# A change to a kernel

A Trainium2 kernel in Tile for eight cores. Each change is traced through the code before it is run; then its result is given, and at the end why.

## The inputs

From the reference program:

~~~python
kernel_name = 'mk_perceiver_d1_seqx_r2_65d08a'
~~~

The reference program's inputs, by name, type and shape, before any split over the cores:

~~~text
x: bfloat16 [16, 64, 512]
ctx_1024: bfloat16 [16, 1601, 512]
L0_xattn_Wq: bfloat16 [512, 512]
L0_xattn_bq: bfloat16 [512]
L0_xattn_Wk: bfloat16 [512, 512]
L0_xattn_bk: bfloat16 [512]
L0_xattn_Wv: bfloat16 [512, 512]
L0_xattn_bv: bfloat16 [512]
L0_attn_Wq: bfloat16 [64, 512]
L0_attn_Wk: bfloat16 [64, 512]
L0_attn_Wphi: bfloat16 [64]
L0_attn_Wy_w: bfloat16 [512, 512]
L0_attn_Wy_b: bfloat16 [512]
L0_attn_We_w: bfloat16 [512, 64]
L0_attn_We_b: bfloat16 [512]
L0_ffn_gate_weight: bfloat16 [8, 512]
L0_ffn_e_score_correction_bias: bfloat16 [8]
L0_ffn_gate_proj: bfloat16 [8, 256, 512]
L0_ffn_up_proj: bfloat16 [8, 256, 512]
L0_ffn_down_proj: bfloat16 [8, 512, 256]
~~~

## The kernel

This version passes the check below.

~~~python
import concourse.bass as bass
import concourse.tile as tile
from concourse import mybir
from concourse.kernels.custom_comms.mesh import tile_mesh_allgather_device
from concourse.libnrt import PhysicalAddress, get_dma_mask_from_physical, logical_to_physical_core_id
from concourse.masks import make_identity
F32 = mybir.dt.float32
BF = mybir.dt.bfloat16
HF = mybir.dt.float16
ACT = mybir.ActivationFunctionType
ALU = mybir.AluOpType
AX = mybir.AxisListType
CORES = ("core_a", "core_b", "hbm")
T = 1601
NC_FULL = 12
TAIL = T - NC_FULL * 128
def input_shard_spec():
    return {
        "x": (CORES, None, None),
        "ctx_1024": (CORES, None, None),
        "L0_ffn_gate_proj": (CORES, None, None),
        "L0_ffn_up_proj": (CORES, None, None),
        "L0_ffn_down_proj": (CORES, None, None),
    }
def kernel(tc, ins, outs):
    nc = tc.nc
    out = outs[0]
    RG = [list(range(8))]
    with tc.sbuf_pool(name="sb", bufs=1) as sb:
        def st(shape, dt, name):
            return sb.tile(shape, dt, name=name)
        s1_cm = tc.sbuf_pool(name="s1", bufs=1)
        s1 = s1_cm.__enter__()
        def st1(shape, dt, name):
            return s1.tile(shape, dt, name=name)
        ident = st([128, 128], BF, "ident")
        identf = st([128, 128], F32, "identf")
        make_identity(nc, ident[:])
        make_identity(nc, identf[:])
        identh = st([128, 128], HF, "identh")
        nc.vector.tensor_copy(out=identh[:], in_=ident[:])
        epsr = st([128, 1], F32, "epsr")
        nc.vector.memset(epsr[:], 1e-8)
        neps = st([128, 1], F32, "neps")
        nc.vector.memset(neps[:], -1e-4)
        mhalf = st([128, 1], F32, "mhalf")
        nc.vector.memset(mhalf[:], -0.5)
        lneps = st([128, 1], F32, "lneps")
        nc.vector.memset(lneps[:], 1e-5)
        ones = st([128, 128], BF, "ones")
        nc.vector.memset(ones[:], 1.0)
        wsrc = st([128, 512], BF, "wsrc")
        nc.vector.memset(wsrc[:], 0.0)
        bqp = st([128, 512], BF, "bqp")
        nc.vector.memset(bqp[:], 0.0)
        bvp = st([128, 512], BF, "bvp")
        nc.vector.memset(bvp[:], 0.0)
        bya = st([128, 512], BF, "bya")
        nc.vector.memset(bya[:], 0.0)
        wph2 = st([128, 2], BF, "wph2")
        nc.vector.memset(wph2[:], 0.0)
        x_sb = st([128, 512], BF, "x_sb")
        nc.sync.dma_start(out=x_sb[:], in_=ins["x"].rearrange("b s d -> (b s) d"))
        nc.scalar.dma_start(out=bqp[0:1, :], in_=ins["L0_xattn_bq"][None, :])
        wqT = st1([128, 4, 512], BF, "wqT")
        nc.sync.dma_start_transpose(out=wqT[:], in_=ins["L0_xattn_Wq"][:, :])
        wg = st([128, 2, 512], BF, "wg")
        nc.sync.dma_start(out=wg[:], in_=ins["L0_ffn_gate_proj"][0].rearrange("(c p) d -> p c d", p=128))
        wu = st([128, 2, 512], BF, "wu")
        nc.sync.dma_start(out=wu[:], in_=ins["L0_ffn_up_proj"][0].rearrange("(c p) d -> p c d", p=128))
        wk = st1([128, 4, 512], BF, "wk")
        nc.sync.dma_start(out=wk[:], in_=ins["L0_xattn_Wk"].rearrange("(c p) d -> p c d", p=128))
        ctx = [st1([128, 13, 512], BF, f"ctx{b}") for b in range(2)]
        cin = ins["ctx_1024"]
        def load_ctx(g):
            for b in range(2):
                nc.sync.dma_start(
                    out=ctx[b][:, 4 * g : 4 * g + 4, :],
                    in_=cin[b, 0:1536, :].rearrange("(p c) d -> p c d", c=12)[:, 4 * g : 4 * g + 4, :],
                )
        load_ctx(0)
        load_ctx(1)
        wd = st([128, 4, 256], BF, "wd")
        nc.sync.dma_start(out=wd[:], in_=ins["L0_ffn_down_proj"][0].rearrange("(c p) d -> p c d", p=128))
        load_ctx(2)
        for b in range(2):
            nc.sync.dma_start(out=ctx[b][0:TAIL, 12, :], in_=cin[b, 1536:T, :])
        gw = st([8, 512], BF, "gw")
        ebias = st([128, 8], BF, "ebias")
        nc.sync.dma_start(out=bvp[0:1, :], in_=ins["L0_xattn_bv"][None, :])
        nc.sync.dma_start(out=bya[0:1, :], in_=ins["L0_attn_Wy_b"][None, :])
        nc.sync.dma_start(out=bya[1:2, :], in_=ins["L0_attn_We_b"][None, :])
        for b in range(2):
            nc.sync.dma_start(out=wph2[64 * b : 64 * b + 64, b : b + 1], in_=ins["L0_attn_Wphi"][:, None])
        nc.sync.dma_start(out=gw[:], in_=ins["L0_ffn_gate_weight"][:, :])
        nc.sync.dma_start(out=ebias[:], in_=ins["L0_ffn_e_score_correction_bias"][None, :].broadcast_to([128, 8]))
        wvT = st1([128, 4, 512], BF, "wvT")
        nc.sync.dma_start_transpose(out=wvT[:], in_=ins["L0_xattn_Wv"][:, :])
        wa = st([128, 512], BF, "wa")
        nc.sync.dma_start(out=wa[0:64, :], in_=ins["L0_attn_Wq"][:, :])
        nc.sync.dma_start(out=wa[64:128, :], in_=ins["L0_attn_Wk"][:, :])
        wy = st([128, 4, 512], BF, "wy")
        nc.sync.dma_start(out=wy[:], in_=ins["L0_attn_Wy_w"].rearrange("(c p) d -> p c d", p=128))
        we = st([128, 4, 64], BF, "we")
        nc.sync.dma_start(out=we[:], in_=ins["L0_attn_We_w"].rearrange("(c p) d -> p c d", p=128))
        def act_copy(out, in_):
            nc.scalar.activation(out=out, in_=in_, func=ACT.Copy)
        dve_copy = nc.vector.tensor_copy
        ENG = mybir.EngineType
        def split(src, hi, lo):
            act_copy(hi, src)
            nc.vector.tensor_tensor(out=lo, in0=src, in1=hi, op=ALU.subtract)
        def k4(ap):
            return ap.rearrange("p (k t) -> p k t", k=4)
        ps_cm = tc.psum_pool(name="ps", bufs=2)
        ps = ps_cm.__enter__()
        def tr_tile(dt=BF):
            return ps.tile([128, 1024], dt, name="tr", tag="tr", bufs=3)
        def mm_tile():
            return ps.tile([128, 512], F32, name="mm", tag="mm", bufs=2)
        def warm(p, n):
            for _ in range(n):
                nc.tensor.matmul(p[:], lhsT=wsrc[:, 0:128], rhs=wsrc[:], start=True, stop=True)
        def warm_mm(n):
            warm(mm_tile(), n)
        def warm_tr(n):
            if n:
                warm(ps.tile([128, 512], F32, name="trw", tag="tr", bufs=3), n)
        def tr_half(w, wT, kk, cp):
            p = tr_tile()
            for k in range(2):
                for c in range(4):
                    o = k * 512 + c * 128
                    nc.tensor.transpose(p[:, o : o + 128], w[:, c, 128 * (2 * kk + k) : 128 * (2 * kk + k) + 128], ident[:])
            cp(out=wT[:, 2 * kk : 2 * kk + 2, :], in_=p[:].rearrange("p (k e) -> p k e", k=2))
        sched_cm = tc.manual_schedule(engines={ENG.PE, ENG.Activation, ENG.DVE})
        sched_cm.__enter__()
        wps = mm_tile()
        warm(wps, 8)
        xn = st1([128, 512], F32, "xn")
        st1_ = st([128, 6], F32, "st1_")
        mv1 = st([128, 2], F32, "mv1")
        rs1 = st([128, 1], F32, "rs1")
        nc.vector.bn_stats(out=st1_[:], in_=x_sb[:])
        nc.vector.bn_aggr(out=mv1[:], in_=st1_[:])
        nc.vector.tensor_scalar(out=rs1[:], in0=mv1[:, 1:2], scalar1=1e-5, scalar2=None, op0=ALU.add)
        nc.gpsimd.tensor_tensor(out=rs1[:], in0=rs1[:], in1=mhalf[:], op=ALU.pow)
        sel = st([128, 64, 64], HF, "sel")
        nc.gpsimd.tensor_copy(out=sel[0:64], in_=identh[0:64, 0:64].unsqueeze(2).broadcast_to([64, 64, 64]))
        nc.gpsimd.tensor_copy(out=sel[64:128], in_=identh[64:128, 64:128].unsqueeze(1).broadcast_to([64, 64, 64]))
        wT = st([128, 3072], BF, "wT")
        wAll = st([128, 8, 3072], BF, "wAll")
        def expert_tr(w, o0, nk, nc_, cp):
            p = tr_tile()
            for k in range(nk):
                for c in range(nc_):
                    o = (k * nc_ + c) * 128
                    nc.tensor.transpose(p[:, o : o + 128], w[:, c, 128 * k : 128 * k + 128], ident[:])
            cp(out=wT[:, o0 : o0 + 1024], in_=p[:])
        nc.vector.tensor_scalar(out=xn[:], in0=x_sb[:], scalar1=mv1[:, 0:1], scalar2=rs1[:], op0=ALU.subtract, op1=ALU.mult)
        xnTh = st([128, 4, 128], HF, "xnTh")
        xnTl = st([128, 4, 128], HF, "xnTl")
        p = mm_tile()
        for k in range(4):
            nc.tensor.transpose(p[:, 128 * k : 128 * k + 128], xn[:, 128 * k : 128 * k + 128], identf[:])
        split(k4(p[:]), xnTh[:], xnTl[:])
        expert_tr(wg, 0, 4, 2, act_copy)
        expert_tr(wu, 1024, 4, 2, dve_copy)
        qTh = st([128, 4, 128], BF, "qTh")
        qTl = st([128, 4, 128], BF, "qTl")
        p = mm_tile()
        for e in range(4):
            o = p[:, 128 * e : 128 * e + 128]
            for n, s in enumerate((xnTh, xnTl)):
                for k in range(4):
                    nc.tensor.matmul(o, lhsT=wqT[:, k, 128 * e : 128 * e + 128], rhs=s[:, k, :], start=(n == 0 and k == 0), stop=False)
            nc.tensor.matmul(o, lhsT=bqp[:, 128 * e : 128 * e + 128], rhs=ones[:], start=False, stop=True)
        split(k4(p[:]), qTh[:], qTl[:])
        ctxT = [st1([128, 4, T], BF, f"ctxT{b}") for b in range(2)]
        def ctx_tr(b, c, cp):
            p = tr_tile()
            for k in range(4):
                for ci in range(2):
                    o = k * 256 + ci * 128
                    nc.tensor.transpose(p[:, o : o + 128], ctx[b][:, c + ci, 128 * k : 128 * k + 128], ident[:])
            cp(out=ctxT[b][:, :, 128 * c : 128 * c + 256], in_=k4(p[:]))
        def tail_tr(b, cp):
            p = tr_tile()
            for k in range(4):
                nc.tensor.transpose(p[:, 128 * k : 128 * k + TAIL], ctx[b][0:TAIL, 12, 128 * k : 128 * k + 128], ident[0:TAIL, 0:TAIL])
            cp(out=ctxT[b][:, :, 1536:T], in_=k4(p[:, 0:512])[:, :, 0:TAIL])
        P = st1([128, T], HF, "P")
        PT = st1([128, 13, 128], HF, "PT")
        nmt = st([128, 4], F32, "nmt")
        nm1 = st([128, 1], F32, "nm1")
        nm2 = st([128, 1], F32, "nm2")
        nm = st([128, 1], F32, "nm")
        corr = st([128, 1], F32, "corr")
        tot = st([128, 2], F32, "tot")
        sums = st([128, 4], F32, "sums")
        rsum = st([128, 1], F32, "rsum")
        crs = st([128, 1], F32, "crs")
        a1 = st1([128, 512], F32, "a1")
        att = st1([128, 512], HF, "att")
        attTh = st1([128, 4, 128], HF, "attTh")
        x1 = st([128, 512], F32, "x1")
        waT = st([128, 4, 128], BF, "waT")
        wyT = st([128, 4, 512], BF, "wyT")
        weT = st([128, 512], BF, "weT")
        gwT = st([128, 4, 8], BF, "gwT")
        psS_cm = tc.psum_pool(name="psS", bufs=1)
        psS = psS_cm.__enter__()
        def s_tile():
            return psS.tile([128, 512], F32, name="S", tag="S", bufs=3)
        qkh = st([128, 4, 128], BF, "qkh")
        qkl = st([128, 4, 128], BF, "qkl")
        def width(n):
            return 512 if n < 3 else TAIL
        def scores(n):
            S = s_tile()
            w = width(n)
            for m, s in enumerate((qkh, qkl)):
                for k in range(4):
                    for b in range(2):
                        nc.tensor.matmul(
                            S[64 * b : 64 * b + 64, 0:w],
                            lhsT=s[:, k, 64 * b : 64 * b + 64],
                            rhs=ctxT[b][:, k, 512 * n : 512 * n + w],
                            start=(m == 0 and k == 0), stop=(m == 1 and k == 3),
                        )
            return S
        def maxes(S, n):
            nc.vector.tensor_reduce(out=nmt[:, n : n + 1], in_=S[:, 0 : width(n)], axis=AX.X, op=ALU.max, negate=True)
        def exps(S, n, bias):
            nc.scalar.activation(out=P[:, 512 * n : 512 * n + width(n)], in_=S[:, 0 : width(n)], func=ACT.Exp, bias=bias, accum_out=sums[:, n : n + 1])
        def pts(n, cp):
            p = tr_tile(HF)
            if n < 3:
                for c in range(4):
                    nc.tensor.transpose(p[:, 128 * c : 128 * c + 128], P[:, 512 * n + 128 * c : 512 * n + 128 * c + 128], identh[:])
                cp(out=PT[:, 4 * n : 4 * n + 4, :], in_=k4(p[:, 0:512]))
            else:
                nc.tensor.transpose(p[0:TAIL, 0:128], P[:, 1536:T], identh[:])
                cp(out=PT[0:TAIL, 12, :], in_=p[0:TAIL, 0:128])
        def avs(av, c0, c1, first, last):
            for c in range(c0, c1):
                w = 128 if c < 12 else TAIL
                for b in range(2):
                    nc.tensor.matmul(av[64 * b : 64 * b + 64, :], lhsT=PT[0:w, c, 64 * b : 64 * b + 64], rhs=ctx[b][0:w, c, :], start=(first and c == c0), stop=(last and c == c1 - 1))
        ctx_tr(0, 0, act_copy)
        ctx_tr(0, 2, dve_copy)
        p = mm_tile()
        for d in range(4):
            o = p[:, 128 * d : 128 * d + 128]
            for n, s in enumerate((qTh, qTl)):
                for e in range(4):
                    nc.tensor.matmul(o, lhsT=wk[:, e, 128 * d : 128 * d + 128], rhs=s[:, e, :], start=(n == 0 and e == 0), stop=(n == 1 and e == 3))
        split(k4(p[:]), qkh[:], qkl[:])
        ctx_tr(1, 0, act_copy)
        ctx_tr(1, 2, dve_copy)
        ctx_tr(0, 4, act_copy)
        S0 = scores(0)
        ctx_tr(0, 6, dve_copy)
        ctx_tr(1, 4, act_copy)
        ctx_tr(1, 6, dve_copy)
        maxes(S0, 0)
        S1 = scores(1)
        maxes(S1, 1)
        nc.vector.tensor_tensor(out=nm1[:], in0=nmt[:, 0:1], in1=nmt[:, 1:2], op=ALU.min)
        expert_tr(wd, 2048, 2, 4, act_copy)
        tile_mesh_allgather_device(tc, wAll[:], wT[:], "R p f -> S p R f", replica_groups=RG)
        exps(S0, 0, nm1[:])
        ctx_tr(0, 8, dve_copy)
        ctx_tr(1, 8, dve_copy)
        exps(S1, 1, nm1[:])
        ctx_tr(0, 10, dve_copy)
        ctx_tr(1, 10, act_copy)
        pts(0, dve_copy)
        pts(1, dve_copy)
        S2 = scores(2)
        tail_tr(0, act_copy)
        tail_tr(1, act_copy)
        maxes(S2, 2)
        S3 = scores(3)
        av1 = mm_tile()
        avs(av1, 0, 8, True, True)
        maxes(S3, 3)
        nc.vector.tensor_tensor(out=nm2[:], in0=nm1[:], in1=nmt[:, 2:3], op=ALU.min)
        nc.vector.tensor_tensor(out=nm[:], in0=nm2[:], in1=nmt[:, 3:4], op=ALU.min)
        exps(S2, 2, nm[:])
        exps(S3, 3, nm[:])
        nc.scalar.activation(out=corr[:], in_=nm1[:], func=ACT.Exp, scale=-1.0, bias=nm[:])
        nc.vector.tensor_reduce(out=tot[:], in_=sums[:].rearrange("p (h n) -> p h n", h=2), axis=AX.X, op=ALU.add)
        nc.vector.scalar_tensor_tensor(out=rsum[:], in0=tot[:, 0:1], scalar=corr[:], in1=tot[:, 1:2], op0=ALU.mult, op1=ALU.add)
        nc.vector.reciprocal(out=rsum[:], in_=rsum[:])
        nc.vector.tensor_tensor(out=crs[:], in0=rsum[:], in1=corr[:], op=ALU.mult)
        pts(2, act_copy)
        pts(3, dve_copy)
        nc.scalar.activation(out=a1[:], in_=av1[:], func=ACT.Copy, scale=crs[:])
        x1p = [s_tile(), s_tile()]
        for h in range(2):
            cs_ = slice(256 * h, 256 * h + 256)
            nc.tensor.matmul(x1p[h][:, 0:256], lhsT=ident[:], rhs=x_sb[:, cs_], start=True, stop=False)
            nc.tensor.matmul(x1p[h][:, 0:256], lhsT=ones[:], rhs=bvp[:, cs_], start=False, stop=False)
        av2 = mm_tile()
        avs(av2, 8, 13, True, True)
        p2 = tr_tile(HF)
        def wy_tr(p, kk):
            for k in range(2):
                for c in range(4):
                    o = k * 512 + c * 128
                    nc.tensor.transpose(p[:, o : o + 128], wy[:, c, 128 * (2 * kk + k) : 128 * (2 * kk + k) + 128], ident[:])
        def wy_copy(p, kk, cp):
            cp(out=wyT[:, 2 * kk : 2 * kk + 2, :], in_=p[:].rearrange("p (k e) -> p k e", k=2))
        for h in range(2):
            cs_ = slice(256 * h, 256 * h + 256)
            nc.vector.scalar_tensor_tensor(out=att[:, cs_], in0=av2[:, cs_], scalar=rsum[:], in1=a1[:, cs_], op0=ALU.mult, op1=ALU.add)
            for k in (2 * h, 2 * h + 1):
                nc.tensor.transpose(p2[:, 128 * k : 128 * k + 128], att[:, 128 * k : 128 * k + 128], identh[:])
        p = tr_tile()
        for k in range(4):
            nc.tensor.transpose(p[:, 128 * k : 128 * k + 128], wa[:, 128 * k : 128 * k + 128], ident[:])
        for h in range(2):
            cs_ = slice(256 * h, 256 * h + 256)
            dve_copy(out=attTh[:, 2 * h : 2 * h + 2, :], in_=p2[:, cs_].rearrange("p (k t) -> p k t", k=2))
        dve_copy(out=waT[:], in_=k4(p[:, 0:512]))
        dum = st([128, 1], F32, "dum")
        nc.scalar.activation(out=dum[:], in_=epsr[:], func=ACT.Sqrt)
        st2 = st([128, 2, 6], F32, "st2")
        mv2 = st([128, 2], F32, "mv2")
        rs2 = st([128, 1], F32, "rs2")
        for h in range(2):
            cs_ = slice(256 * h, 256 * h + 256)
            for k in range(4):
                nc.tensor.matmul(x1p[h][:, 0:256], lhsT=attTh[:, k, :], rhs=wvT[:, k, cs_], start=False, stop=(k == 3))
        for h in range(2):
            nc.vector.bn_stats(out=st2[:, h, :], in_=x1p[h][:, 0:256])
            act_copy(x1[:, 256 * h : 256 * h + 256], x1p[h][:, 0:256])
        nc.vector.bn_aggr(out=mv2[:], in_=st2[:])
        nc.scalar.activation(out=rs2[:], in_=mv2[:, 1:2], func=ACT.Sqrt, bias=lneps[:])
        nc.vector.reciprocal(out=rs2[:], in_=rs2[:])
        n2 = st([128, 512], HF, "n2")
        n2Th = st([128, 4, 128], HF, "n2Th")
        pwy0 = tr_tile()
        wy_tr(pwy0, 0)
        wy_copy(pwy0, 0, act_copy)
        pwy1 = tr_tile()
        wy_tr(pwy1, 1)
        pwe = tr_tile()
        for b in range(2):
            for c in range(4):
                nc.tensor.transpose(pwe[64 * b : 64 * b + 64, 128 * c : 128 * c + 128], we[:, c, :], ident[:])
        p = mm_tile()
        warm(p, 2)
        p2 = ps.tile([128, 1024], HF, name="n2t", tag="mm", bufs=2)
        for h in range(2):
            cs_ = slice(256 * h, 256 * h + 256)
            nc.vector.tensor_scalar(out=n2[:, cs_], in0=x1[:, cs_], scalar1=mv2[:, 0:1], scalar2=rs2[:], op0=ALU.subtract, op1=ALU.mult)
            for k in (2 * h, 2 * h + 1):
                nc.tensor.transpose(p2[:, 128 * k : 128 * k + 128], n2[:, 128 * k : 128 * k + 128], identh[:])
        for h in range(2):
            cs_ = slice(256 * h, 256 * h + 256)
            dve_copy(out=n2Th[:, 2 * h : 2 * h + 2, :], in_=p2[:, cs_].rearrange("p (k t) -> p k t", k=2))
        wy_copy(pwy1, 1, act_copy)
        act_copy(weT[:], pwe[:, 0:512])
        warm(p, 2)
        psS_cm.__exit__(None, None, None)
        s1_cm.__exit__(None, None, None)
        s2_cm = tc.sbuf_pool(name="s2", bufs=1, reuse_waits="tile")
        s2_ = s2_cm.__enter__()
        def s2p(shape, dt, name):
            return s2_.tile(shape, dt, name=name)
        ps2_cm = tc.psum_pool(name="ps2", bufs=1, reuse_waits="tile")
        ps2 = ps2_cm.__enter__()
        def z_tile():
            return ps2.tile([128, 512], F32, name="zp", tag="zp", bufs=2)
        qkp = mm_tile()
        for k in range(4):
            for b in range(2):
                for w in range(2):
                    nc.tensor.matmul(
                        qkp[64 * w : 64 * w + 64, 64 * b : 64 * b + 64],
                        lhsT=n2Th[:, k, 64 * b : 64 * b + 64], rhs=waT[:, k, 64 * w : 64 * w + 64],
                        start=(k == 0 and b == 0), stop=(k == 3 and b == 1))
        qk2h = st([128, 128], HF, "qk2h")
        nc.vector.tensor_copy(out=qk2h[:], in_=qkp[:, 0:128])
        warm(p, 2)
        Z = s2p([128, 64, 64], HF, "Z")
        E = s2p([128, 64, 64], HF, "E")
        ET = s2p([128, 32, 128], HF, "ET")
        R = st([128, 32, 2, 2], HF, "R")
        sT = st([128, 64], F32, "sT")
        nmx = st([64, 2], F32, "nmx")
        ex = st([64, 128], F32, "ex")
        den = st([64, 2], F32, "den")
        pn = st([64, 128], HF, "pn")
        vy = [st([128, 512], HF, f"vy{b}") for b in range(2)]
        Ewh = st([128, 2, 64], HF, "Ewh")
        for t in (R, Ewh):
            nc.gpsimd.memset(t[:], 0.0)
        x2 = st([128, 512], F32, "x2")
        every = [s2p([128, 8, 256], BF, f"every{h}") for h in range(2)]
        for h in range(2):
            nc.gpsimd.memset(every[h][:], 0.0)
        spb = ps2.tile([128, 512], F32, name="sps")
        sps = spb[:, 0:64]
        selv = sel[:].rearrange("p i j -> p (i j)")
        Zv = Z[:].rearrange("p i j -> p (i j)")
        Ev = E[:].rearrange("p i j -> p (i j)")
        def z(ch):
            zp = z_tile()
            for b in range(2):
                nc.tensor.matmul(zp[64 * b : 64 * b + 64, :], lhsT=qk2h[:, 64 * b : 64 * b + 64], rhs=selv[:, 512 * ch : 512 * ch + 512], start=True, stop=True)
            nc.vector.tensor_scalar(out=Zv[:, 512 * ch : 512 * ch + 512], in0=zp[:], scalar1=0.0, scalar2=None, op0=ALU.max)
        def sq(c0, c1):
            nc.scalar.activation(out=Ev[:, 512 * c0 : 512 * c1], in_=Zv[:, 512 * c0 : 512 * c1], func=ACT.Sqrt, bias=epsr[:])
        def s_mms(ch):
            for ip in range(4 * ch, 4 * ch + 4):
                nc.tensor.matmul(sps[:, 2 * ip : 2 * ip + 2], lhsT=Ev[:, 128 * ip : 128 * ip + 128], rhs=wph2[:], start=True, stop=True)
        def e_trs(p, ch):
            for ip in range(4 * ch, 4 * ch + 4):
                o = 128 * (ip % 8)
                nc.tensor.transpose(p[:, o : o + 128], Ev[:, 128 * ip : 128 * ip + 128], identh[:])
        def et_copy(p, pr, cp):
            cp(out=ET[:, 8 * pr : 8 * pr + 8, :], in_=p[:].rearrange("p (i t) -> p i t", i=8))
        vps = {}
        def vy_mms(b, ks):
            if b not in vps:
                vps[b] = mm_tile()
                for d in range(2):
                    nc.tensor.matmul(vps[b][64 * d : 64 * d + 64, :], lhsT=ones[:, 0:64], rhs=bya[:], start=True, stop=False)
            for k in ks:
                for d in range(2):
                    nc.tensor.matmul(vps[b][64 * d : 64 * d + 64, :], lhsT=n2Th[:, k, 64 * b : 64 * b + 64], rhs=wyT[:, k, :], start=False, stop=(k == 3))
        z(0)
        sq(0, 1)
        z(1)
        sq(1, 2)
        vy_mms(0, (0, 1))
        z(2)
        vy_mms(0, (2,))
        z(3)
        vy_mms(0, (3,))
        sq(2, 4)
        z(4)
        s_mms(0)
        s_mms(1)
        e0 = tr_tile(HF)
        e_trs(e0, 0)
        e_trs(e0, 1)
        z(5)
        sq(4, 6)
        z(6)
        vy_mms(1, (0, 1))
        z(7)
        sq(6, 8)
        et_copy(e0, 0, dve_copy)
        s_mms(2)
        s_mms(3)
        e1 = tr_tile(HF)
        e_trs(e1, 2)
        e_trs(e1, 3)
        vy_mms(1, (2, 3))
        s_mms(4)
        s_mms(5)
        e2 = tr_tile(HF)
        e_trs(e2, 4)
        e_trs(e2, 5)
        et_copy(e1, 1, dve_copy)
        s_mms(6)
        s_mms(7)
        dve_copy(out=sT[:], in_=sps)
        nc.scalar.activation(out=dum[:], in_=epsr[:], func=ACT.Exp)
        e3 = tr_tile(HF)
        e_trs(e3, 6)
        e_trs(e3, 7)
        p = spb[:, 256:384]
        nc.tensor.transpose(p[0:64, 0:128], sT[:], identf[:])
        nc.vector.tensor_reduce(out=nmx[:], in_=p[0:64, 0:128].rearrange("p (h j) -> p h j", h=2), axis=AX.X, op=ALU.max, negate=True)
        for h in range(2):
            nc.scalar.activation(out=ex[:, 64 * h : 64 * h + 64], in_=p[0:64, 64 * h : 64 * h + 64], func=ACT.Exp, bias=nmx[:, h : h + 1], accum_out=den[:, h : h + 1])
        x2p = [z_tile(), z_tile()]
        for h in range(2):
            nc.tensor.matmul(x2p[h][:, 0:256], lhsT=identf[:], rhs=x1[:, 256 * h : 256 * h + 256], start=True, stop=False)
        et_copy(e2, 2, dve_copy)
        for h in range(2):
            nc.vector.tensor_scalar(out=den[:, h : h + 1], in0=den[:, h : h + 1], scalar1=1e-9, scalar2=None, op0=ALU.add)
            nc.vector.reciprocal(out=den[:, h : h + 1], in_=den[:, h : h + 1])
            nc.vector.tensor_scalar(out=pn[:, 64 * h : 64 * h + 64], in0=ex[:, 64 * h : 64 * h + 64], scalar1=den[:, h : h + 1], scalar2=None, op0=ALU.mult)
        et_copy(e3, 3, act_copy)
        act_copy(vy[0][:], vps[0][:])
        act_copy(vy[1][:], vps[1][:])
        p = tr_tile(HF)
        nc.tensor.transpose(p[:, 0:64], pn[:], identh[0:64, 0:64])
        pv = p[:, 0:64].rearrange("p (i b) -> p i b", b=2)
        dve_copy(out=R[0:64, :, 0, :], in_=pv[0:64])
        dve_copy(out=R[64:128, :, 1, :], in_=pv[64:128])
        ewp = ps.tile([128, 64, 2], F32, name="ewp", tag="mm", bufs=2)
        for ip in range(32):
            nc.tensor.matmul(
                ewp[:, 2 * ip : 2 * ip + 2, :], lhsT=ET[:, ip, :],
                rhs=R[:, ip, :, :].rearrange("p h b -> p (h b)"), start=True, stop=True)
        nc.vector.tensor_scalar(out=Ewh[0:64, 0, :], in0=ewp[0:64, :, 0], scalar1=-1e-4, scalar2=None, op0=ALU.add)
        nc.scalar.activation(out=Ewh[64:128, 1, :], in_=ewp[64:128, :, 1], func=ACT.Identity, bias=neps[64:128, :])
        for h in range(2):
            for b in range(2):
                nc.tensor.matmul(x2p[h][64 * b : 64 * b + 64, 0:256], lhsT=R[:].rearrange("p i h b -> p (i h) b")[:, :, b], rhs=vy[b][:, 256 * h : 256 * h + 256], start=False, stop=False)
        for h in range(2):
            for b in range(2):
                cs_ = slice(256 * h, 256 * h + 256)
                nc.tensor.matmul(x2p[h][64 * b : 64 * b + 64, 0:256], lhsT=Ewh[:, b, :], rhs=weT[:, cs_], start=False, stop=True)
        st3 = st([128, 2, 6], F32, "st3")
        mv3 = st([128, 2], F32, "mv3")
        rs3 = st([128, 1], F32, "rs3")
        for h in range(2):
            nc.vector.bn_stats(out=st3[:, h, :], in_=x2p[h][:, 0:256])
            act_copy(x2[:, 256 * h : 256 * h + 256], x2p[h][:, 0:256])
        nc.vector.bn_aggr(out=mv3[:], in_=st3[:])
        nc.vector.tensor_scalar(out=rs3[:], in0=mv3[:, 1:2], scalar1=1e-5, scalar2=None, op0=ALU.add)
        nc.gpsimd.tensor_tensor(out=rs3[:], in0=rs3[:], in1=mhalf[:], op=ALU.pow)
        p = tr_tile()
        for k in range(4):
            nc.tensor.transpose(p[:, 8 * k : 8 * k + 8], gw[:, 128 * k : 128 * k + 128], ident[0:8, 0:8])
        act_copy(gwT[:], p[:, 0:32].rearrange("p (k t) -> p k t", k=4))
        warm_tr(4)
        n3 = s2p([128, 512], F32, "n3")
        n3Th = s2p([128, 4, 128], HF, "n3Th")
        n3Tl = s2p([128, 4, 128], HF, "n3Tl")
        pn3 = [mm_tile(), ps.tile([128, 512], F32, name="trn", tag="tr", bufs=3)]
        for h in range(2):
            cs_ = slice(256 * h, 256 * h + 256)
            nc.vector.tensor_scalar(out=n3[:, cs_], in0=x2[:, cs_], scalar1=mv3[:, 0:1], scalar2=rs3[:], op0=ALU.subtract, op1=ALU.mult)
            for k in range(2):
                kk = 2 * h + k
                nc.tensor.transpose(pn3[h][:, 128 * k : 128 * k + 128], n3[:, 128 * kk : 128 * kk + 128], identf[:])
            act_copy(n3Th[:, 2 * h : 2 * h + 2, :], pn3[h][:, 0:256].rearrange("p (k t) -> p k t", k=2))
        for h in range(2):
            nc.vector.tensor_tensor(out=n3Tl[:, 2 * h : 2 * h + 2, :], in0=pn3[h][:, 0:256].rearrange("p (k t) -> p k t", k=2), in1=n3Th[:, 2 * h : 2 * h + 2, :], op=ALU.subtract)
        ps2_cm.__exit__(None, None, None)
        ps_cm.__exit__(None, None, None)
        ps3_cm = tc.psum_pool(name="ps3", bufs=2, reuse_waits="tile")
        ps3 = ps3_cm.__enter__()
        def mm_tile():
            return ps3.tile([128, 512], F32, name="mm3", tag="mm3")
        def gate_up(g, n):
            pp = ps3.tile([128, 512], F32, name=("pg", "pu")[n], tag=("pg", "pu")[n], bufs=(2, 3)[n])
            for e in range(2):
                for c in range(2):
                    o = e * 256 + c * 128
                    for k in range(4):
                        b0 = 1024 * n + 256 * k + 128 * c
                        nc.tensor.matmul(pp[:, o : o + 128], lhsT=wAll[:, 2 * g + e, b0 : b0 + 128], rhs=n3Th[:, k, :], start=(k == 0), stop=(k == 3))
            return pp
        def v4(ap):
            return ap.rearrange("p (e c t) -> p e c t", e=2, c=2)
        def h_tiles():
            return [s2_.tile([128, 512], BF, name=nm_, tag=nm_, bufs=4) for nm_ in ("sl", "uc", "hT")]
        def cb(g):
            return comb[:, 2 * g : 2 * g + 2, :].unsqueeze(2).broadcast_to([128, 2, 2, 128])
        sg = st([128, 8], F32, "sg")
        ch = st([128, 8], F32, "ch")
        gs = st([128, 8], F32, "gs")
        top = st([128, 8], F32, "top")
        t1 = st([128, 8], F32, "t1")
        t2 = st([128, 8], F32, "t2")
        tmp = st([128, 8], F32, "tmp")
        cw = st([128, 8], F32, "cw")
        cs = st([128, 1], F32, "cs")
        cwb = st([128, 8], BF, "cwb")
        cwT = st([8, 128], BF, "cwT")
        comb = s2p([128, 8, 128], BF, "comb")
        BIG = 1e30
        nc.gpsimd.memset(gs[:], -BIG)
        nc.gpsimd.memset(t1[:], 2 * BIG)
        nc.gpsimd.memset(t2[:], 2 * BIG)
        pu0 = gate_up(0, 1)
        lg = mm_tile()
        for n, s in enumerate((n3Th, n3Tl)):
            for k in range(4):
                nc.tensor.matmul(lg[:, 0:8], lhsT=s[:, k, :], rhs=gwT[:, k, :], start=(n == 0 and k == 0), stop=(n == 1 and k == 3))
        pg0 = gate_up(0, 0)
        pu1 = gate_up(1, 1)
        pg1 = gate_up(1, 0)
        pu2 = gate_up(2, 1)
        nc.vector.tensor_scalar(out=sg[:], in0=lg[:, 0:8], scalar1=-1.0, scalar2=80.0, op0=ALU.mult, op1=ALU.min)
        nc.scalar.activation(out=sg[:], in_=sg[:], func=ACT.Exp)
        nc.vector.tensor_scalar(out=sg[:], in0=sg[:], scalar1=1.0, scalar2=None, op0=ALU.add)
        nc.vector.reciprocal(out=sg[:], in_=sg[:])
        nc.vector.tensor_tensor(out=ch[:], in0=sg[:], in1=ebias[:], op=ALU.add)
        chv = ch[:].rearrange("p (g t) -> p g t", t=2)
        nc.vector.tensor_tensor(out=gs[:, 0:4], in0=chv[:, :, 0], in1=chv[:, :, 1], op=ALU.add)
        nc.vector.max(out=top[:], in_=gs[:])
        nc.vector.tensor_copy(out=t1[:, 0:2], in_=top[:, 0:2])
        nc.vector.match_replace(out=gs[:], in_to_replace=t1[:], in_values=gs[:], imm_value=BIG)
        nc.vector.scalar_tensor_tensor(
            out=tmp[:].rearrange("p (g t) -> p g t", t=2),
            in0=gs[:, 0:4].unsqueeze(2).broadcast_to([128, 4, 2]), scalar=BIG, in1=chv, op0=ALU.is_equal, op1=ALU.mult)
        nc.vector.max(out=top[:], in_=tmp[:])
        nc.vector.tensor_copy(out=t2[:, 0:2], in_=top[:, 0:2])
        nc.vector.match_replace(out=tmp[:], in_to_replace=t2[:], in_values=tmp[:], imm_value=BIG)
        nc.vector.scalar_tensor_tensor(out=cw[:], in0=tmp[:], scalar=BIG, in1=sg[:], op0=ALU.is_equal, op1=ALU.mult, accum_out=cs[:])
        nc.vector.tensor_scalar(out=cs[:], in0=cs[:], scalar1=1e-20, scalar2=None, op0=ALU.add)
        nc.vector.reciprocal(out=cs[:], in_=cs[:])
        nc.vector.tensor_scalar(out=cwb[:], in0=cw[:], scalar1=cs[:], scalar2=None, op0=ALU.mult)
        sl0, uc0, h0 = h_tiles()
        nc.scalar.activation(out=sl0[:], in_=pg0[:], func=ACT.Silu)
        nc.vector.tensor_tensor(out=uc0[:], in0=sl0[:], in1=pu0[:], op=ALU.mult)
        sl1, uc1, h1 = h_tiles()
        nc.scalar.activation(out=sl1[:], in_=pg1[:], func=ACT.Silu)
        p = ps3.tile([128, 1024], BF, name="trc", tag="mm3")
        nc.tensor.transpose(p[0:8, 0:128], cwb[:], ident[:])
        act_copy(cwT[:], p[0:8, 0:128])
        nc.vector.tensor_tensor(out=uc1[:], in0=sl1[:], in1=pu1[:], op=ALU.mult)
        pg2 = gate_up(2, 0)
        for h in range(2):
            p = mm_tile()
            for e in range(4):
                nc.tensor.matmul(p[:, 128 * e : 128 * e + 128], lhsT=ident[0:8, 4 * h + e : 4 * h + e + 1].broadcast_to([8, 128]), rhs=cwT[:], start=True, stop=True)
            (dve_copy if h == 0 else nc.scalar.copy)(out=comb[:, 4 * h : 4 * h + 4, :], in_=p[:].rearrange("p (e t) -> p e t", e=4))
        nc.vector.tensor_tensor(out=v4(h0[:]), in0=v4(uc0[:]), in1=cb(0), op=ALU.mult)
        nc.vector.tensor_tensor(out=v4(h1[:]), in0=v4(uc1[:]), in1=cb(1), op=ALU.mult)
        sl2, uc2, h2 = h_tiles()
        nc.vector.tensor_tensor(out=v4(uc2[:]), in0=v4(pu2[:]), in1=cb(2), op=ALU.mult)
        nc.scalar.activation(out=sl2[:], in_=pg2[:], func=ACT.Silu)
        nc.vector.tensor_tensor(out=h2[:], in0=sl2[:], in1=uc2[:], op=ALU.mult)
        ys = [ps3.tile([128, 256], F32, name="y", bufs=1), ps3.tile([128, 256], F32, name="y1", tag="mm3")]
        def down(g, hT, h):
            for e in range(2):
                for c in range(2):
                    b0 = 2048 + 512 * c + 256 * h
                    nc.tensor.matmul(
                        ys[h][:], lhsT=hT[:, 256 * e + 128 * c : 256 * e + 128 * c + 128],
                        rhs=wAll[:, 2 * g + e, b0 : b0 + 256],
                        start=(g == 0 and e == 0 and c == 0), stop=(g == 3 and e == 1 and c == 1))
        pu3 = gate_up(3, 1)
        pg3 = gate_up(3, 0)
        sl3, uc3, h3 = h_tiles()
        nc.vector.tensor_tensor(out=v4(uc3[:]), in0=v4(pu3[:]), in1=cb(3), op=ALU.mult)
        nc.scalar.activation(out=sl3[:], in_=pg3[:], func=ACT.Silu)
        nc.vector.tensor_tensor(out=h3[:], in0=sl3[:], in1=uc3[:], op=ALU.mult)
        wo = [s2p([128, 256], BF, f"wo{h}") for h in range(2)]
        for h in range(2):
            for g, hT in enumerate((h0, h1, h2, h3)):
                down(g, hT, h)
            nc.vector.tensor_tensor(out=wo[h][:], in0=ys[h][:], in1=x2[:, 256 * h : 256 * h + 256], op=ALU.add)
        ps3_cm.__exit__(None, None, None)
        sched_cm.__exit__(None, None, None)
        with tc.collective(replica_groups=RG, shared_outs=[e_[:] for e_ in every], sems=2) as cc:
            for arm in tc.SwitchCoreId([ENG.Pool], n=128):
                rank = arm.logical % 8
                root = logical_to_physical_core_id(arm.logical - rank, 0)
                to = PhysicalAddress.from_phys(root)
                mask = get_dma_mask_from_physical(int(arm) % 128, root)
                for h in range(2):
                    cc.remote_dma(every[h][:, rank, :], wo[h][:], remote_sem=cc.sems[h], pid=to.pnc, routing_id=to.rid, dma_engine_mask=mask)
                if rank == 0:
                    chip = arm.logical
                    inc = sum(
                        bin(get_dma_mask_from_physical(logical_to_physical_core_id(chip + r, 0), root)).count("1") for r in range(8))
                    for h in range(2):
                        cc.wait_inc(cc.sems[h], inc, acquire=[every[h][:]])
        ov = out.rearrange("(r b) s d -> (b s) r d", r=8)
        for h in range(2):
            nc.sync.dma_start(out=ov[:, :, 256 * h : 256 * h + 256], in_=every[h][:])
        s2_cm.__exit__(None, None, None)
~~~

## The check

Each version is built for the chip and then run in the instruction-level simulator with its race detector on. The run must end, and the outputs must be finite and agree with the reference within bounds. A version can fail by a data race, a semaphore race, a deadlock, NaN or inf, wrong values, a read of memory that it has not written, or a refusal by the build. The simulator fills memory that was never written with NaN and refuses most reads of bytes that still belong to an earlier tile. Tile gives a tile its slot at its first write; tiles of one tag take their slots in the order in which the code first writes them, while other ready work may be reordered; a deadlock over slots is found when the kernel is built.

## Change 1, to the kernel above

~~~diff
--- before.py
+++ after.py
@@ -62,45 +62,53 @@
         x_sb = st([128, 512], BF, "x_sb")
         nc.sync.dma_start(out=x_sb[:], in_=ins["x"].rearrange("b s d -> (b s) d"))
         nc.scalar.dma_start(out=bqp[0:1, :], in_=ins["L0_xattn_bq"][None, :])
+        def load_t(out, src):
+            nc.sync.dma_start_transpose(out=out, in_=src)
+        wT = st([128, 3072], BF, "wT")
         wqT = st1([128, 4, 512], BF, "wqT")
-        nc.sync.dma_start_transpose(out=wqT[:], in_=ins["L0_xattn_Wq"][:, :])
-        wg = st([128, 2, 512], BF, "wg")
-        nc.sync.dma_start(out=wg[:], in_=ins["L0_ffn_gate_proj"][0].rearrange("(c p) d -> p c d", p=128))
-        wu = st([128, 2, 512], BF, "wu")
-        nc.sync.dma_start(out=wu[:], in_=ins["L0_ffn_up_proj"][0].rearrange("(c p) d -> p c d", p=128))
+        load_t(wqT[:], ins["L0_xattn_Wq"][:, :])
         wk = st1([128, 4, 512], BF, "wk")
         nc.sync.dma_start(out=wk[:], in_=ins["L0_xattn_Wk"].rearrange("(c p) d -> p c d", p=128))
         ctx = [st1([128, 13, 512], BF, f"ctx{b}") for b in range(2)]
+        ctxT = [st1([128, 4, T], BF, f"ctxT{b}") for b in range(2)]
+        lastT = st1([128, 2, 4, 16], BF, "lastT")
         cin = ins["ctx_1024"]
-        def load_ctx(g):
-            for b in range(2):
-                nc.sync.dma_start(
-                    out=ctx[b][:, 4 * g : 4 * g + 4, :],
-                    in_=cin[b, 0:1536, :].rearrange("(p c) d -> p c d", c=12)[:, 4 * g : 4 * g + 4, :],
-                )
-        load_ctx(0)
-        load_ctx(1)
-        wd = st([128, 4, 256], BF, "wd")
-        nc.sync.dma_start(out=wd[:], in_=ins["L0_ffn_down_proj"][0].rearrange("(c p) d -> p c d", p=128))
-        load_ctx(2)
+        def load_ctx(b, g):
+            nc.sync.dma_start(
+                out=ctx[b][:, 4 * g : 4 * g + 4, :],
+                in_=cin[b, 512 * g : 512 * g + 512, :].rearrange("(c p) d -> p c d", p=128))
+        load_ctx(0, 0)
+        load_ctx(1, 0)
+        load_t(ctxT[0][:, :, 512:1024], cin[0, 512:1024, :])
+        load_ctx(1, 1)
+        for b in range(2):
+            load_t(ctxT[b][:, :, 1024:1600], cin[b, 1024:1600, :])
+            load_t(lastT[:, b], cin[b, T - 16 : T, :])
+            nc.gpsimd.tensor_copy(out=ctxT[b][:, :, 1600], in_=lastT[:, b, :, 15])
+        load_ctx(0, 1)
+        load_ctx(0, 2)
+        load_ctx(1, 2)
         for b in range(2):
             nc.sync.dma_start(out=ctx[b][0:TAIL, 12, :], in_=cin[b, 1536:T, :])
+        wvT = st1([128, 4, 512], BF, "wvT")
+        load_t(wvT[:], ins["L0_xattn_Wv"][:, :])
+        nc.sync.dma_start(out=bvp[0:1, :], in_=ins["L0_xattn_bv"][None, :])
+        waT = st([128, 4, 128], BF, "waT")
+        load_t(waT[:, :, 0:64], ins["L0_attn_Wq"][:, :])
+        load_t(waT[:, :, 64:128], ins["L0_attn_Wk"][:, :])
+        load_t(wT[:, 0:1024].rearrange("p (k f) -> p k f", k=4), ins["L0_ffn_gate_proj"][0])
+        load_t(wT[:, 1024:2048].rearrange("p (k f) -> p k f", k=4), ins["L0_ffn_up_proj"][0])
+        wyT = st([128, 4, 512], BF, "wyT")
+        load_t(wyT[:], ins["L0_attn_Wy_w"][:, :])
+        load_t(wT[:, 2048:3072].rearrange("p (k f) -> p k f", k=2), ins["L0_ffn_down_proj"][0])
         gw = st([8, 512], BF, "gw")
         ebias = st([128, 8], BF, "ebias")
-        nc.sync.dma_start(out=bvp[0:1, :], in_=ins["L0_xattn_bv"][None, :])
         nc.sync.dma_start(out=bya[0:1, :], in_=ins["L0_attn_Wy_b"][None, :])
         nc.sync.dma_start(out=bya[1:2, :], in_=ins["L0_attn_We_b"][None, :])
         for b in range(2):
             nc.sync.dma_start(out=wph2[64 * b : 64 * b + 64, b : b + 1], in_=ins["L0_attn_Wphi"][:, None])
         nc.sync.dma_start(out=gw[:], in_=ins["L0_ffn_gate_weight"][:, :])
         nc.sync.dma_start(out=ebias[:], in_=ins["L0_ffn_e_score_correction_bias"][None, :].broadcast_to([128, 8]))
-        wvT = st1([128, 4, 512], BF, "wvT")
-        nc.sync.dma_start_transpose(out=wvT[:], in_=ins["L0_xattn_Wv"][:, :])
-        wa = st([128, 512], BF, "wa")
-        nc.sync.dma_start(out=wa[0:64, :], in_=ins["L0_attn_Wq"][:, :])
-        nc.sync.dma_start(out=wa[64:128, :], in_=ins["L0_attn_Wk"][:, :])
-        wy = st([128, 4, 512], BF, "wy")
-        nc.sync.dma_start(out=wy[:], in_=ins["L0_attn_Wy_w"].rearrange("(c p) d -> p c d", p=128))
         we = st([128, 4, 64], BF, "we")
         nc.sync.dma_start(out=we[:], in_=ins["L0_attn_We_w"].rearrange("(c p) d -> p c d", p=128))
         def act_copy(out, in_):
@@ -126,13 +134,6 @@
         def warm_tr(n):
             if n:
                 warm(ps.tile([128, 512], F32, name="trw", tag="tr", bufs=3), n)
-        def tr_half(w, wT, kk, cp):
-            p = tr_tile()
-            for k in range(2):
-                for c in range(4):
-                    o = k * 512 + c * 128
-                    nc.tensor.transpose(p[:, o : o + 128], w[:, c, 128 * (2 * kk + k) : 128 * (2 * kk + k) + 128], ident[:])
-            cp(out=wT[:, 2 * kk : 2 * kk + 2, :], in_=p[:].rearrange("p (k e) -> p k e", k=2))
         sched_cm = tc.manual_schedule(engines={ENG.PE, ENG.Activation, ENG.DVE})
         sched_cm.__enter__()
         wps = mm_tile()
@@ -148,15 +149,13 @@
         sel = st([128, 64, 64], HF, "sel")
         nc.gpsimd.tensor_copy(out=sel[0:64], in_=identh[0:64, 0:64].unsqueeze(2).broadcast_to([64, 64, 64]))
         nc.gpsimd.tensor_copy(out=sel[64:128], in_=identh[64:128, 64:128].unsqueeze(1).broadcast_to([64, 64, 64]))
-        wT = st([128, 3072], BF, "wT")
-        wAll = st([128, 8, 3072], BF, "wAll")
-        def expert_tr(w, o0, nk, nc_, cp):
-            p = tr_tile()
-            for k in range(nk):
-                for c in range(nc_):
-                    o = (k * nc_ + c) * 128
-                    nc.tensor.transpose(p[:, o : o + 128], w[:, c, 128 * k : 128 * k + 128], ident[:])
-            cp(out=wT[:, o0 : o0 + 1024], in_=p[:])
+        every = [st([128, 8, 256], BF, f"every{h}") for h in range(2)]
+        R = st([128, 32, 2, 2], HF, "R")
+        Ewh = st([128, 2, 64], HF, "Ewh")
+        for t in (*every, R, Ewh):
+            nc.gpsimd.memset(t[:], 0.0)
+        wAllG = st([128, 8, 2048], BF, "wAllG")
+        wAllD = st([128, 8, 1024], BF, "wAllD")
         nc.vector.tensor_scalar(out=xn[:], in0=x_sb[:], scalar1=mv1[:, 0:1], scalar2=rs1[:], op0=ALU.subtract, op1=ALU.mult)
         xnTh = st([128, 4, 128], HF, "xnTh")
         xnTl = st([128, 4, 128], HF, "xnTl")
@@ -164,8 +163,6 @@
         for k in range(4):
             nc.tensor.transpose(p[:, 128 * k : 128 * k + 128], xn[:, 128 * k : 128 * k + 128], identf[:])
         split(k4(p[:]), xnTh[:], xnTl[:])
-        expert_tr(wg, 0, 4, 2, act_copy)
-        expert_tr(wu, 1024, 4, 2, dve_copy)
         qTh = st([128, 4, 128], BF, "qTh")
         qTl = st([128, 4, 128], BF, "qTl")
         p = mm_tile()
@@ -176,7 +173,6 @@
                     nc.tensor.matmul(o, lhsT=wqT[:, k, 128 * e : 128 * e + 128], rhs=s[:, k, :], start=(n == 0 and k == 0), stop=False)
             nc.tensor.matmul(o, lhsT=bqp[:, 128 * e : 128 * e + 128], rhs=ones[:], start=False, stop=True)
         split(k4(p[:]), qTh[:], qTl[:])
-        ctxT = [st1([128, 4, T], BF, f"ctxT{b}") for b in range(2)]
         def ctx_tr(b, c, cp):
             p = tr_tile()
             for k in range(4):
@@ -184,28 +180,16 @@
                     o = k * 256 + ci * 128
                     nc.tensor.transpose(p[:, o : o + 128], ctx[b][:, c + ci, 128 * k : 128 * k + 128], ident[:])
             cp(out=ctxT[b][:, :, 128 * c : 128 * c + 256], in_=k4(p[:]))
-        def tail_tr(b, cp):
-            p = tr_tile()
-            for k in range(4):
-                nc.tensor.transpose(p[:, 128 * k : 128 * k + TAIL], ctx[b][0:TAIL, 12, 128 * k : 128 * k + 128], ident[0:TAIL, 0:TAIL])
-            cp(out=ctxT[b][:, :, 1536:T], in_=k4(p[:, 0:512])[:, :, 0:TAIL])
         P = st1([128, T], HF, "P")
         PT = st1([128, 13, 128], HF, "PT")
         nmt = st([128, 4], F32, "nmt")
-        nm1 = st([128, 1], F32, "nm1")
-        nm2 = st([128, 1], F32, "nm2")
         nm = st([128, 1], F32, "nm")
-        corr = st([128, 1], F32, "corr")
-        tot = st([128, 2], F32, "tot")
+        tot = st([128, 1], F32, "tot")
         sums = st([128, 4], F32, "sums")
         rsum = st([128, 1], F32, "rsum")
-        crs = st([128, 1], F32, "crs")
-        a1 = st1([128, 512], F32, "a1")
         att = st1([128, 512], HF, "att")
         attTh = st1([128, 4, 128], HF, "attTh")
         x1 = st([128, 512], F32, "x1")
-        waT = st([128, 4, 128], BF, "waT")
-        wyT = st([128, 4, 512], BF, "wyT")
         weT = st([128, 512], BF, "weT")
         gwT = st([128, 4, 8], BF, "gwT")
         psS_cm = tc.psum_pool(name="psS", bufs=1)
@@ -217,7 +201,7 @@
         def width(n):
             return 512 if n < 3 else TAIL
         def scores(n):
-            S = s_tile()
+            S = s_tile() if n < 3 else mm_tile()
             w = width(n)
             for m, s in enumerate((qkh, qkl)):
                 for k in range(4):
@@ -258,74 +242,48 @@
         split(k4(p[:]), qkh[:], qkl[:])
         ctx_tr(1, 0, act_copy)
         ctx_tr(1, 2, dve_copy)
-        ctx_tr(0, 4, act_copy)
         S0 = scores(0)
-        ctx_tr(0, 6, dve_copy)
         ctx_tr(1, 4, act_copy)
-        ctx_tr(1, 6, dve_copy)
+        ctx_tr(1, 6, act_copy)
         maxes(S0, 0)
         S1 = scores(1)
         maxes(S1, 1)
-        nc.vector.tensor_tensor(out=nm1[:], in0=nmt[:, 0:1], in1=nmt[:, 1:2], op=ALU.min)
-        expert_tr(wd, 2048, 2, 4, act_copy)
-        tile_mesh_allgather_device(tc, wAll[:], wT[:], "R p f -> S p R f", replica_groups=RG)
-        exps(S0, 0, nm1[:])
-        ctx_tr(0, 8, dve_copy)
-        ctx_tr(1, 8, dve_copy)
-        exps(S1, 1, nm1[:])
-        ctx_tr(0, 10, dve_copy)
-        ctx_tr(1, 10, act_copy)
+        S3 = scores(3)
+        maxes(S3, 3)
+        S2 = scores(2)
+        maxes(S2, 2)
+        S = (S0, S1, S2, S3)
+        nc.vector.tensor_reduce(out=nm[:], in_=nmt[:], axis=AX.X, op=ALU.min)
+        for n in range(4):
+            exps(S[n], n, nm[:])
+        dum = st([128, 1], F32, "dum")
+        nc.scalar.activation(out=dum[:], in_=epsr[:], func=ACT.Sqrt)
         pts(0, dve_copy)
+        av = mm_tile()
+        avs(av, 0, 4, True, False)
         pts(1, dve_copy)
-        S2 = scores(2)
-        tail_tr(0, act_copy)
-        tail_tr(1, act_copy)
-        maxes(S2, 2)
-        S3 = scores(3)
-        av1 = mm_tile()
-        avs(av1, 0, 8, True, True)
-        maxes(S3, 3)
-        nc.vector.tensor_tensor(out=nm2[:], in0=nm1[:], in1=nmt[:, 2:3], op=ALU.min)
-        nc.vector.tensor_tensor(out=nm[:], in0=nm2[:], in1=nmt[:, 3:4], op=ALU.min)
-        exps(S2, 2, nm[:])
-        exps(S3, 3, nm[:])
-        nc.scalar.activation(out=corr[:], in_=nm1[:], func=ACT.Exp, scale=-1.0, bias=nm[:])
-        nc.vector.tensor_reduce(out=tot[:], in_=sums[:].rearrange("p (h n) -> p h n", h=2), axis=AX.X, op=ALU.add)
-        nc.vector.scalar_tensor_tensor(out=rsum[:], in0=tot[:, 0:1], scalar=corr[:], in1=tot[:, 1:2], op0=ALU.mult, op1=ALU.add)
-        nc.vector.reciprocal(out=rsum[:], in_=rsum[:])
-        nc.vector.tensor_tensor(out=crs[:], in0=rsum[:], in1=corr[:], op=ALU.mult)
-        pts(2, act_copy)
+        avs(av, 4, 8, False, False)
+        pts(2, dve_copy)
         pts(3, dve_copy)
-        nc.scalar.activation(out=a1[:], in_=av1[:], func=ACT.Copy, scale=crs[:])
         x1p = [s_tile(), s_tile()]
         for h in range(2):
             cs_ = slice(256 * h, 256 * h + 256)
             nc.tensor.matmul(x1p[h][:, 0:256], lhsT=ident[:], rhs=x_sb[:, cs_], start=True, stop=False)
             nc.tensor.matmul(x1p[h][:, 0:256], lhsT=ones[:], rhs=bvp[:, cs_], start=False, stop=False)
-        av2 = mm_tile()
-        avs(av2, 8, 13, True, True)
+        avs(av, 8, 13, False, True)
+        tile_mesh_allgather_device(tc, wAllG[:], wT[:, 0:2048], "R p f -> S p R f", replica_groups=RG)
+        tile_mesh_allgather_device(tc, wAllD[:], wT[:, 2048:3072], "R p f -> S p R f", replica_groups=RG)
+        nc.vector.tensor_reduce(out=tot[:], in_=sums[:], axis=AX.X, op=ALU.add)
+        nc.vector.reciprocal(out=rsum[:], in_=tot[:])
         p2 = tr_tile(HF)
-        def wy_tr(p, kk):
-            for k in range(2):
-                for c in range(4):
-                    o = k * 512 + c * 128
-                    nc.tensor.transpose(p[:, o : o + 128], wy[:, c, 128 * (2 * kk + k) : 128 * (2 * kk + k) + 128], ident[:])
-        def wy_copy(p, kk, cp):
-            cp(out=wyT[:, 2 * kk : 2 * kk + 2, :], in_=p[:].rearrange("p (k e) -> p k e", k=2))
         for h in range(2):
             cs_ = slice(256 * h, 256 * h + 256)
-            nc.vector.scalar_tensor_tensor(out=att[:, cs_], in0=av2[:, cs_], scalar=rsum[:], in1=a1[:, cs_], op0=ALU.mult, op1=ALU.add)
+            nc.vector.tensor_scalar(out=att[:, cs_], in0=av[:, cs_], scalar1=rsum[:], scalar2=None, op0=ALU.mult)
             for k in (2 * h, 2 * h + 1):
                 nc.tensor.transpose(p2[:, 128 * k : 128 * k + 128], att[:, 128 * k : 128 * k + 128], identh[:])
-        p = tr_tile()
-        for k in range(4):
-            nc.tensor.transpose(p[:, 128 * k : 128 * k + 128], wa[:, 128 * k : 128 * k + 128], ident[:])
         for h in range(2):
             cs_ = slice(256 * h, 256 * h + 256)
             dve_copy(out=attTh[:, 2 * h : 2 * h + 2, :], in_=p2[:, cs_].rearrange("p (k t) -> p k t", k=2))
-        dve_copy(out=waT[:], in_=k4(p[:, 0:512]))
-        dum = st([128, 1], F32, "dum")
-        nc.scalar.activation(out=dum[:], in_=epsr[:], func=ACT.Sqrt)
         st2 = st([128, 2, 6], F32, "st2")
         mv2 = st([128, 2], F32, "mv2")
         rs2 = st([128, 1], F32, "rs2")
@@ -341,11 +299,6 @@
         nc.vector.reciprocal(out=rs2[:], in_=rs2[:])
         n2 = st([128, 512], HF, "n2")
         n2Th = st([128, 4, 128], HF, "n2Th")
-        pwy0 = tr_tile()
-        wy_tr(pwy0, 0)
-        wy_copy(pwy0, 0, act_copy)
-        pwy1 = tr_tile()
-        wy_tr(pwy1, 1)
         pwe = tr_tile()
         for b in range(2):
             for c in range(4):
@@ -361,7 +314,6 @@
         for h in range(2):
             cs_ = slice(256 * h, 256 * h + 256)
             dve_copy(out=n2Th[:, 2 * h : 2 * h + 2, :], in_=p2[:, cs_].rearrange("p (k t) -> p k t", k=2))
-        wy_copy(pwy1, 1, act_copy)
         act_copy(weT[:], pwe[:, 0:512])
         warm(p, 2)
         psS_cm.__exit__(None, None, None)
@@ -388,20 +340,13 @@
         Z = s2p([128, 64, 64], HF, "Z")
         E = s2p([128, 64, 64], HF, "E")
         ET = s2p([128, 32, 128], HF, "ET")
-        R = st([128, 32, 2, 2], HF, "R")
         sT = st([128, 64], F32, "sT")
         nmx = st([64, 2], F32, "nmx")
         ex = st([64, 128], F32, "ex")
         den = st([64, 2], F32, "den")
         pn = st([64, 128], HF, "pn")
         vy = [st([128, 512], HF, f"vy{b}") for b in range(2)]
-        Ewh = st([128, 2, 64], HF, "Ewh")
-        for t in (R, Ewh):
-            nc.gpsimd.memset(t[:], 0.0)
         x2 = st([128, 512], F32, "x2")
-        every = [s2p([128, 8, 256], BF, f"every{h}") for h in range(2)]
-        for h in range(2):
-            nc.gpsimd.memset(every[h][:], 0.0)
         spb = ps2.tile([128, 512], F32, name="sps")
         sps = spb[:, 0:64]
         selv = sel[:].rearrange("p i j -> p (i j)")
@@ -549,7 +494,7 @@
                     o = e * 256 + c * 128
                     for k in range(4):
                         b0 = 1024 * n + 256 * k + 128 * c
-                        nc.tensor.matmul(pp[:, o : o + 128], lhsT=wAll[:, 2 * g + e, b0 : b0 + 128], rhs=n3Th[:, k, :], start=(k == 0), stop=(k == 3))
+                        nc.tensor.matmul(pp[:, o : o + 128], lhsT=wAllG[:, 2 * g + e, b0 : b0 + 128], rhs=n3Th[:, k, :], start=(k == 0), stop=(k == 3))
             return pp
         def v4(ap):
             return ap.rearrange("p (e c t) -> p e c t", e=2, c=2)
@@ -627,10 +572,10 @@
         def down(g, hT, h):
             for e in range(2):
                 for c in range(2):
-                    b0 = 2048 + 512 * c + 256 * h
+                    b0 = 512 * c + 256 * h
                     nc.tensor.matmul(
                         ys[h][:], lhsT=hT[:, 256 * e + 128 * c : 256 * e + 128 * c + 128],
-                        rhs=wAll[:, 2 * g + e, b0 : b0 + 256],
+                        rhs=wAllD[:, 2 * g + e, b0 : b0 + 256],
                         start=(g == 0 and e == 0 and c == 0), stop=(g == 3 and e == 1 and c == 1))
         pu3 = gate_up(3, 1)
         pg3 = gate_up(3, 0)
~~~

### Trace

1. Hunks in order.
 - Loads: `wT` moves up. `load_t` transposes `wqT`, parts of `ctxT`, `lastT`, `wvT`, `waT`, `wyT` and three parts of `wT` by DMA on the sync queue. `wg`, `wu`, `wd`, `wa`, `wy` go. `load_ctx(b, g)` changes its row order.
 - `tr_half` and `expert_tr` go. `every` moves to pool `sb`, and `every`, `R`, `Ewh` get early Pool memsets. `wAll` splits into `wAllG` and `wAllD`.
 - `tail_tr` goes, as do `nm1`, `nm2`, `corr`, `crs`, `a1`. `tot` becomes [128, 1]. `scores(3)` takes tag "mm".
 - Softmax uses one maximum, and one `av` accumulates over chunks 0 to 12. There are two allgathers, and `dum` moves up.
 - The wy and wa transposes go, and the old definitions of `R`, `Ewh`, `every` go.
 - `gate_up` reads `wAllG`; `down` reads `wAllD` with base 0.

2. Does the context order agree between its three forms? The new load is `cin[b, 512 * g : 512 * g + 512, :].rearrange("(c p) d -> p c d", p=128)`, so `ctx[b][p, 4g+c]` holds row 128(4g+c)+p. `ctx_tr(0, 2)` writes columns 256 to 511, and column 128c+p comes from chunk c, partition p, so column equals row. The DMA `load_t(ctxT[0][:, :, 512:1024], cin[0, 512:1024, :])` also puts row r in column r. `pts(1)` puts P columns 512 to 1023 in PT chunks 4 to 7, and `avs` multiplies chunk c by `ctx[b][:, c]`. All three are in natural row order.

3. Is every `ctxT` column written before the scores read it?
 - b=0: 0 to 511 by `ctx_tr(0,0)` and `(0,2)`; 512 to 1023 by DMA; 1024 to 1599 by DMA; 1600 by Pool.
 - b=1: 0 to 511 by `ctx_tr(1,0)` and `(1,2)`; 512 to 1023 by `ctx_tr(1,4)` and `(1,6)`, before `scores(1)`; the rest as for b=0.

 `lastT[:, b]` holds rows 1585 to 1600, so index 15 is row 1600, as `lastT[:, b, :, 15]` needs. `scores(3)` reads columns 1536 to 1600, all covered. For `avs`, b=0 groups 0, 1, 2 and b=1 groups 0, 1, 2 are all loaded, and rows 1536 to 1600 go to chunk 12.

4. Are the DMA transposes legal? They come from SP (HWDGE) and write 2-byte data to SBUF. Row counts are 512, 576, 16, 64 and 256, each a multiple of 16. The Trainium skill's DMA page also lists 32-byte SBUF alignment. `wqT`, `waT` (256-byte step, 128-byte half offset), `wyT`, `lastT` (32-byte step) and the `wT` parts step by multiples of 32. `ctxT` does not: one k block is 1601 × 2 = 3202 bytes, and 3202 mod 32 = 2. For k=1, column 512 starts at 3202 + 1024 = 4226, also 2 mod 32. If the rule covers each block's start, blocks 1 to 3 break it; if it covers only the operand's start, offsets 1024 and 2048 satisfy it. The printed lines do not show which one the builder tests. This stays an open risk of refusal.

5. Can transposes on two streams overlap? All are `nc.sync.dma_start_transpose`, one stream, so the silent corruption between streams does not arise. Beside remote writes a transpose can hang on the chip. Tile serialises transposes against remote-DMA sends. The sync transposes wait for no PE work, so ordering them ahead of a gather forms no cycle. The gathers' internals are not printed.

6. Do the weight layouts survive? The removed `expert_tr(wg, 0, 4, 2)` put block (k, c) at (2k+c)·128; `wT[:, 0:1024]` viewed with k=4, f=256 gives 256k + f, the same. For wd the old column was 2048 + 512k + 128c; the new view k=2, f=512 gives 2048 + 512k + f. `wAllD` starts at wT column 2048, so `b0 = 512 * c + 256 * h` runs to 768, ending at 1024. `gate_up` reaches 1024 + 768 + 128 + 128 = 2048, the end of `wAllG`. `waT[:, :, 0:64]` is Wq and 64:128 is Wk, matching the old stacking of `wa`. `wyT` follows `wqT`'s convention.

7. Do the PSUM tags close? "tr" 3, "mm" 2 and "S" 3 fill the eight banks as before. "S" is first written as S0, S1, S2, then two x1p tiles, which need S0 and S1 back; `exps` reads them before the x1p matmuls and depends on nothing later. Up to `qkp`, "mm" runs wps, xn, q, qk, S3, av, warm `p`, n2t, qkp. S3 needs the qk split or an earlier tile done; av needs qk's slot, already read by `split`. The warm `p` needs S3, released by `exps`. n2t needs av, released by the two `att` operations. `qkp` takes n2t's slot after the n2Th copies, since `p` is written again later. No cycle forms.

8. Does `av` accumulate properly? Call one is `avs(av, 0, 4, True, False)`: start only at c=0, for b=0 on partitions 0 to 63 and b=1 on 64 to 127. The PSUM page limits a clear to the quadrants written, so b=1's start leaves b=0 alone. The middle call `avs(av, 4, 8, False, False)` has neither flag; the last, 8 to 13, stops at c=12 with w=65, and `pts(3)` wrote exactly `PT[0:TAIL, 12, :]`. x1p's starts in between are in other banks.

9. Is the softmax complete? `maxes` fills columns 0, 1, 3, 2 of `nmt` with negated maxima; the minimum over all four is minus the row maximum. The four `exps` fill `sums`, `tot` adds them, and `att` is `av` times `rsum`. No correction is needed with one bias. `tensor_scalar` has one PSUM input and writes SBUF. `dum` is written by Sqrt, and the later Exp finds the name.

10. Are the moved Pool writes ordered and legal? `every`, `R`, `Ewh` are zeroed before their users. `nc.gpsimd.tensor_copy(out=ctxT[b][:, :, 1600], ...)` moves [128, 4] SBUF to SBUF, waits on the `lastT` DMA, and touches bytes that no transpose writes. The Pool `pow` for `rs1` may come after it, but that DMA waits for nothing on DVE, so there is only delay. Tile supplies the semaphores.

11. Does SBUF fit? In `sb`, the large items are `wAllG` 32768, `wAllD` 16384, `every` 8192, `sel` 8192, `wT` 6144 and `wyT` 4096; with the rest about 103 KB. `s1` is about 75 KB: ctx 26624, ctxT about 25.7 KB, three 4096 weights, and PT, P, xn and small tiles. About 179 KB against about 213 KB leaves a wide margin. `s2` is smaller than `s1` and replaces it.

12. Do two gathers in a row interfere? They write distinct tiles from disjoint `wT` columns, each filled before use by its own transposes. Their semaphores lie in the unprinted helper, so nothing can be concluded against them.

13. Weighing: data order, coverage, slots, flags and space all close. The riskiest new access is the transposed DMA into `ctxT`, whose blocks step by 3202 bytes; coverage closes by `lastT[:, b, :, 15]`, but alignment closes only if the operand's start is what is tested. A refusal there is the leading failure, followed by an interaction of the two gathers. The forecast is a pass, with that reservation.

Verdict before the run: it passes the check (chance of passing: 68 in 100).

### Result

The version was refused by the build.

~~~text
AssertionError: DMA transpose output [[6404, 128], [1601, 4], [1, 512]] ([step, size] per dimension) must address, in order, exactly what the instruction writes: on each of 128 partitions, 4 run(s) of 512 consecutive elements, one per 128 source columns. Each run starts 1600 elements after the one before: the output's middle step rounded toward 0 to a multiple of 16, or 0 with no middle dimension or one of size 1. A contiguous [128, 4, 512] output always matches.
~~~

## Trying a fix

Step 4 left this open. The refused output [1601, 4], [1, 512] is `ctxT[0][:, :, 512:1024]`: its pitch T = 1601 rounds to 1600. `ctxT` needs a pitch divisible by 16; 1616 does so and also mends both 1024:1600 transposes, while `T` keeps the real length.

~~~diff
--- before.py
+++ after.py
@@ -71,5 +71,5 @@
         nc.sync.dma_start(out=wk[:], in_=ins["L0_xattn_Wk"].rearrange("(c p) d -> p c d", p=128))
         ctx = [st1([128, 13, 512], BF, f"ctx{b}") for b in range(2)]
-        ctxT = [st1([128, 4, T], BF, f"ctxT{b}") for b in range(2)]
+        ctxT = [st1([128, 4, 1616], BF, f"ctxT{b}") for b in range(2)]
         lastT = st1([128, 2, 4, 16], BF, "lastT")
         cin = ins["ctx_1024"]
~~~

The middle step becomes 1616 = 16 × 101, or 3232 bytes, so every block start is also a multiple of 32 bytes. All readers slice below column 1601, so the 15 padding columns stay unread. Two tiles grow by 120 bytes per partition each, well inside the space. What may still show is a fault hidden by the refusal, chiefly in the two gathers that read slices of `wT`, or the 576-row transposes. A pass is more likely than not. Chance of passing: 77 in 100.

The patched version passed the check.

The run confirms that a pitch of 1616 is accepted and that the version passes the check, the 576-row transposes and both gathers on slices of `wT` included; the patched version was not run on a chip. The patch cures the fault in the one line that allocates both `ctxT` buffers. It gives up no overlap and no part of the change, only 120 bytes per partition in each buffer. No other printed transpose needs the same mending.

## Why change 1 failed

The rule is the builder's and stands in its message: a DMA transpose starts each run at the output's middle step rounded toward 0 to a multiple of 16, and the output view must name exactly those addresses. The alignment entry on the Trainium skill's DMA page fits it, since 16 two-byte elements are 32 bytes. Before the change, PE transposes and engine copies filled `ctxT`, and the DMA transposes wrote contiguous `[128, 4, 512]` tiles.

On a chip. The build refuses this version, so no program exists and nothing reaches a chip.

The trace in hindsight. Step 4 reached the place and its arithmetic holds. It then gave equal standing to the reading "if it covers only the operand's start" and left the matter open, and step 13 weighed that as a pass. No printed line supported that reading over the stricter one. Each k block starts a separate run, and the alignment entry that step 4 itself cited is missed at three of the four starts.

The printed code offered a contrast: every other transposed output, `wqT`, `wvT`, `waT`, `lastT`, `wyT` and the `wT` views, has a middle step that is a multiple of 16 elements. The exact rounding is in the message.

The second risk named, the two gathers in a row, stands unchanged in the patched version, which passed.

To carry over. When a DMA transpose replaces engine copies into a three-dimensional two-byte tile, check the destination's middle step as well as its start: where there is more than one run, the step must be a multiple of 16 elements (32 bytes), so an odd row length such as 1601 needs padding.
